# A change to a kernel

A Trainium2 kernel in Tile for eight cores. Each change is traced through the code before it is run; then its result is given, and at the end why.

## The inputs

From the reference program:

~~~python
kernel_name = 'mk_adj_ffn_d2_adj_r2_8b69b6'
~~~

The reference program's inputs, by name, type and shape, before any split over the cores:

~~~text
x: bfloat16 [32, 256, 128]
adj: bfloat16 [256, 256]
L0_gnn_bias_in: bfloat16 [256, 128]
L0_gnn_bias_out: bfloat16 [256, 128]
L0_gnn_gate_w_in: bfloat16 [128, 1]
L0_gnn_gate_b_in: bfloat16 [256, 1]
L0_gnn_gate_w_out: bfloat16 [128, 1]
L0_gnn_gate_b_out: bfloat16 [256, 1]
L0_gnn_loop_gate: bfloat16 [128, 1]
L0_ffn_U_i: bfloat16 [128, 128]
L0_ffn_V_i: bfloat16 [128, 128]
L0_ffn_b_i: bfloat16 [128]
L0_ffn_U_f: bfloat16 [128, 128]
L0_ffn_V_f: bfloat16 [128, 128]
L0_ffn_b_f: bfloat16 [128]
L0_ffn_U_c: bfloat16 [128, 128]
L0_ffn_V_c: bfloat16 [128, 128]
L0_ffn_b_c: bfloat16 [128]
L0_ffn_U_o: bfloat16 [128, 128]
L0_ffn_V_o: bfloat16 [128, 128]
L0_ffn_b_o: bfloat16 [128]
L1_gnn_W1: bfloat16 [256, 128]
L1_gnn_b1: bfloat16 [256]
L1_gnn_g1: bfloat16 [256]
L1_gnn_be1: bfloat16 [256]
L1_gnn_W2: bfloat16 [128, 256]
L1_gnn_b2: bfloat16 [128]
L1_gnn_g2: bfloat16 [128]
L1_gnn_be2: bfloat16 [128]
L1_ffn_Wg: bfloat16 [128, 8]
L1_ffn_bg: bfloat16 [8]
L1_ffn_W1: bfloat16 [8, 128, 512]
L1_ffn_b1: bfloat16 [8, 512]
L1_ffn_W2: bfloat16 [8, 512, 128]
L1_ffn_b2: bfloat16 [8, 128]
~~~

## The kernel

This version passes the check below.

~~~python
from contextlib import ExitStack
import concourse.bass as bass
import concourse.tile as tile
from concourse import mybir
from concourse.libnrt import PhysicalAddress, get_dma_mask_from_physical, logical_to_physical_core_id
from concourse.masks import make_identity
F32 = mybir.dt.float32
BF = mybir.dt.bfloat16
U32 = mybir.dt.uint32
ACT = mybir.ActivationFunctionType
ALU = mybir.AluOpType
AX = mybir.AxisListType
BYHAND = {mybir.EngineType.PE, mybir.EngineType.Activation, mybir.EngineType.DVE, mybir.EngineType.Pool}
L = 8
WARM = 20
G = 2
LNEXP = "natural_log_exp_and_others"
ARS = "abs_reciprocal_sqrt_and_small"
def input_shard_spec():
    return {"x": (("core_a", "core_b", "hbm"), None, None)}
def kernel(tc, ins, outs):
    nc = tc.nc
    out = outs[0]
    x = ins["x"]
    K = 256 // L
    N = K
    B = 4
    S2 = L // 2
    groups = [list(range(8))]
    with (
        tc.sbuf_pool(name="cst", bufs=1) as cp,
        tc.sbuf_pool(name="wrk", bufs=3) as wp,
        tc.sbuf_pool(name="bigp", bufs=1) as bp,
    ):
        ident = cp.tile([128, 128], BF, name="ident")
        make_identity(nc, ident[:])
        x_tm = cp.tile([128, 4, 2, 128], BF, name="x_tm")
        adj = cp.tile([128, 2, 256], BF, name="adj")
        w3k = cp.tile([128, 3], BF, name="w3k")
        gbb = cp.tile([128, 2, 2], BF, name="gbb")
        bias = cp.tile([128, 2, 2, 128], BF, name="bias")
        for c, eng in ((0, nc.sync), (1, nc.scalar)):
            eng.dma_start(out=x_tm[:, 2 * c:2 * c + 2].rearrange("p b h d -> p b (h d)"),
                          in_=x[2 * c:2 * c + 2, :, :].rearrange("b (p h) d -> p b (h d)", h=2))
        for i, nm in enumerate(("L0_gnn_gate_w_in", "L0_gnn_gate_w_out", "L0_gnn_loop_gate")):
            nc.sync.dma_start(out=w3k[:, i:i + 1], in_=ins[nm][:, :])
        nc.sync.dma_start(out=adj[:].rearrange("p h m -> p (h m)"), in_=ins["adj"][:, :].rearrange("(p h) m -> p (h m)", h=2))
        for i, nm in enumerate(("L0_gnn_gate_b_in", "L0_gnn_gate_b_out")):
            nc.sync.dma_start(out=gbb[:, i], in_=ins[nm][:, :].rearrange("(p h) o -> p (h o)", h=2))
        for i, nm in enumerate(("L0_gnn_bias_in", "L0_gnn_bias_out")):
            nc.sync.dma_start(out=bias[:, i].rearrange("p h d -> p (h d)"), in_=ins[nm][:, :].rearrange("(p h) d -> p (h d)", h=2))
        Uw = cp.tile([128, 3, 128], BF, name="Uw")
        Vw = cp.tile([128, 3, 128], BF, name="Vw")
        br = cp.tile([128, 128], BF, name="br")
        nc.gpsimd.memset(br[:], 0.0)
        for gi, gn in enumerate("cio"):
            nc.sync.dma_start(out=Uw[:, gi], in_=ins["L0_ffn_U_" + gn][:, :])
        for gi, gn in enumerate("cio"):
            nc.sync.dma_start(out=br[gi:gi + 1], in_=ins["L0_ffn_b_" + gn][:].rearrange("(o p) -> o p", o=1))
        for gi, gn in enumerate("cio"):
            nc.sync.dma_start(out=Vw[:, gi], in_=ins["L0_ffn_V_" + gn][:, :])
        rowB = cp.tile([48, 128], BF, name="rowB")
        for r0, n, ap in (
            (0, 2, ins["L1_gnn_g1"][:].rearrange("(r c) -> r c", c=128)),
            (2, 2, ins["L1_gnn_be1"][:].rearrange("(r c) -> r c", c=128)),
            (4, 1, ins["L1_gnn_g2"][:].rearrange("(r c) -> r c", c=128)),
            (5, 1, ins["L1_gnn_be2"][:].rearrange("(r c) -> r c", c=128)),
            (6, 32, ins["L1_ffn_b1"][:, :].rearrange("e (t c) -> (e t) c", c=128)),
        ):
            nc.sync.dma_start(out=rowB[r0:r0 + n, :], in_=ap)
        w1n = cp.tile([128, 2, 128], BF, name="w1n")
        nc.sync.dma_start(out=w1n[:], in_=ins["L1_gnn_W1"][:, :].rearrange("(h p) d -> p h d", p=128))
        w2n = cp.tile([128, 256], BF, name="w2n")
        nc.sync.dma_start(out=w2n[:], in_=ins["L1_gnn_W2"][:, :])
        wg = cp.tile([128, 8], BF, name="wg")
        nc.sync.dma_start(out=wg[:], in_=ins["L1_ffn_Wg"][:, :])
        bg = cp.tile([128, 8], BF, name="bg")
        nc.sync.dma_start(out=bg[:], in_=ins["L1_ffn_bg"][:].rearrange("(o e) -> o e", o=1).to_broadcast([128, 8]))
        eb2 = cp.tile([128, 128], BF, name="eb2")
        wdb = cp.tile([128, 8, 128], BF, name="wdb")
        ew1 = cp.tile([128, 8, 512], BF, name="ew1")
        ew2 = cp.tile([128, 8, 4, 128], BF, name="ew2")
        for e in range(0, 8, 4):
            nc.sync.dma_start(out=ew1[:, e:e + 4], in_=ins["L1_ffn_W1"][e:e + 4].rearrange("e d h -> d e h"))
            nc.sync.dma_start(out=ew2[:, e:e + 4], in_=ins["L1_ffn_W2"][e:e + 4].rearrange("e (t p) d -> p (e t) d", p=128))
        cmat = cp.tile([128, 128], BF, name="cmat")
        ocol = cp.tile([128, 1], BF, name="ocol")
        nc.vector.memset(ocol[:], 1.0 / 128)
        ones1 = cp.tile([128, 1], BF, name="ones1")
        nc.vector.memset(ones1[:], 1.0)
        omat = cp.tile([128, 128], BF, name="omat")
        nc.vector.memset(omat[:], 1.0 / 128)
        thr1 = cp.tile([128, 1], BF, name="thr1")
        nc.vector.memset(thr1[:], -(2.0 ** -14))
        epsc = cp.tile([128, 2], F32, name="epsc")
        nc.vector.memset(epsc[:, 0:1], 1e-5)
        nc.vector.memset(epsc[:, 1:2], 1.0)
        nc.scalar.preload_act_table_set(LNEXP)
        mhalf = cp.tile([128, 2], F32, name="mhalf")
        nc.gpsimd.memset(mhalf[:], -0.5)
        def rsq(dst, src):
            nc.scalar.activation(dst, src, ACT.Ln, bias=epsc[:, 0:1])
            nc.scalar.activation(dst, dst, ACT.Exp, scale=-0.5)
        def ars(dst, src):
            return nc.scalar.activation(dst, src, ACT.Abs_reciprocal_sqrt, bias=epsc[:, 0:1])
        x1T = bp.tile([128, 4, 2, 128], BF, name="x1T")
        x2T = bp.tile([128, 4, 2, 128], BF, name="x2T")
        hs = bp.tile([128, B, L, N], BF, name="hs")
        xls = bp.tile([128, B, L, N], BF, name="xls")
        sel = cp.tile([128, 3, N], BF, name="sel")
        nc.gpsimd.tensor_copy(sel[:], ident[:, 0:3].unsqueeze(2).to_broadcast([128, 3, N]))
        colsB = cp.tile([128, 48], F32, name="colsB")
        AhT = cp.tile([128, 2, 256], BF, name="AhT")
        w1T = cp.tile([128, 256], BF, name="w1T")
        w2T = cp.tile([128, 2, 128], BF, name="w2T")
        def spin(ps, n):
            for _ in range(n):
                nc.tensor.matmul(ps, lhsT=ident[:], rhs=x_tm[:, 0:2].rearrange("p b h d -> p (b h d)"), start=True, stop=True)
        with tc.psum_pool(name="psA", bufs=4) as pa, tc.psum_pool(name="psL", bufs=1) as pl, tc.sbuf_pool(name="lst", bufs=2) as lp:
            def pbank(shape, dt=F32):
                return pa.tile(shape, dt, name="pb", tag="pb")
            def xj(t, j):
                return t[:, j // 2, j % 2]
            gsls = [slice(2 * g, 2 * g + 2) for g in range(G)]
            adjT = cp.tile([128, 2, 256], BF, name="adjT")
            adjs = adj[:].rearrange("p h (q r) -> p h r q", r=2)
            xT = bp.tile([128, 8, 128], BF, name="xT")
            w3c = cp.tile([128, 3], BF, name="w3c")
            gb = cp.tile([128, 2, 3], F32, name="gb")
            nc.gpsimd.memset(gb[:], 0.0)
            nc.gpsimd.tensor_copy(gb[:, :, 0], gbb[:, 0])
            nc.gpsimd.tensor_copy(gb[:, :, 1], gbb[:, 1])
            st = wp.tile([128, 8, 6], F32, name="st")
            mv = wp.tile([128, 8, 2], F32, name="mv")
            rstd = wp.tile([128, 8], F32, name="rstd")
            nbias = wp.tile([128, 2, 4], F32, name="nbias")
            xn = bp.tile([128, 4, 2, 128], BF, name="xn")
            zg = [wp.tile([128, 2, 2, 3], F32, name=f"zg{g}") for g in range(G)]
            sg = [wp.tile([128, 2, 2, 3], F32, name=f"sg{g}") for g in range(G)]
            gs = [wp.tile([128, 2, 2], F32, name=f"gs{g}") for g in range(G)]
            x1 = bp.tile([128, 4, 2, 128], BF, name="x1")
            xl = bp.tile([128, 4, 2, 128], BF, name="xl")
            pxt = pbank([128, 8, 128], BF)
            pgp = pbank([128, 3, 32])
            pgs = [pgp[:, 1 + g, 0:16].rearrange("p (q c) -> p q c", c=4) for g in range(G)]
            pw = pgp[:, 0, 0:3]
            def stats(dst, agg, src, g):
                for q in range(4):
                    nc.vector.bn_stats(dst[:, q], xj(src, 4 * g + q))
                for q in range(4):
                    nc.vector.bn_aggr(agg[:, q], dst[:, q])
            def norm_tiles(dst, src, mvx, r, g, qs):
                for q in qs:
                    nc.vector.tensor_scalar(xj(dst, 4 * g + q), xj(src, 4 * g + q), mvx[:, q, 0:1], r[:, q:q + 1], ALU.subtract, ALU.mult)
            def norm_act(dst, src, mvx, r, g, qs):
                for q in qs:
                    nc.scalar.activation(xj(dst, 4 * g + q), xj(src, 4 * g + q), ACT.Identity, bias=nbias[:, g, q:q + 1], scale=r[:, q:q + 1])
            def nb(mvx, r, g):
                nc.vector.scalar_tensor_tensor(nbias[:, g], mvx[:, :, 0], -1.0, r, ALU.mult, ALU.mult)
            def zgate(g):
                nc.vector.tensor_tensor(zg[g][:].rearrange("p b h c -> p (b h) c"), pgs[g][:, :, 0:3],
                                        rstd[:, 4 * g:4 * g + 4].unsqueeze(2).to_broadcast([128, 4, 3]), ALU.mult)
                nc.vector.tensor_tensor(zg[g][:].rearrange("p b h c -> p b (h c)"), zg[g][:].rearrange("p b h c -> p b (h c)"),
                                        gb[:].rearrange("p h c -> p (h c)").unsqueeze(1).to_broadcast([128, 2, 6]), ALU.add)
            def agg_mm(g):
                p = pbank([128, 2, 2, 128])
                for nh in range(2):
                    for mh in range(2):
                        nc.tensor.matmul(p[:, nh], lhsT=adjT[:, mh, nh * 128:(nh + 1) * 128], rhs=xn[:, gsls[g], mh],
                                         start=(mh == 0), stop=(mh == 1))
                return p
            def sv(g, c):
                return sg[g][:, :, :, c].unsqueeze(3).to_broadcast([128, 2, 2, 128])
            def v_in(g, v):
                for b2 in range(2):
                    nc.gpsimd.tensor_tensor(v[:, b2], bias[:, 0], sg[g][:, b2, :, 0].unsqueeze(2).to_broadcast([128, 2, 128]), ALU.mult)
            def v_out(g, v):
                for b2 in range(2):
                    for h in range(2):
                        nc.scalar.activation(v[:, b2, h], bias[:, 1, h], ACT.Copy, scale=sg[g][:, b2, h, 1:2])
            def ln2(g):
                st2 = wp.tile([128, 4, 6], F32, name="st2")
                mv2 = wp.tile([128, 4, 2], F32, name="mv2")
                rstd2 = wp.tile([128, 4], F32, name="rstd2")
                stats(st2[:], mv2[:], x1, g)
                rsq(rstd2[:], mv2[:, :, 1])
                return mv2, rstd2
            def xl_T(g):
                pt = pbank([128, 2, 2, 128], BF)
                for q in range(4):
                    nc.tensor.transpose(pt[:, q // 2, q % 2], xj(xl, 4 * g + q), ident[:])
                return pt
            def xl_evac(g, pt, engs):
                for b2 in range(2):
                    dst = xls[:, 2 * g + b2].rearrange("p (s h) k -> p h k s", h=2)
                    src = pt[:, b2].rearrange("p h (k s) -> p h k s", s=S2)
                    if engs[b2] == "v":
                        nc.vector.tensor_copy(dst, src)
                    else:
                        nc.scalar.copy(dst, src)
            hw = cp.tile([128, 2, B, N], BF, name="hw")
            hst = cp.tile([128, B, N], BF, name="hst")
            cst = cp.tile([128, B, N], F32, name="cst")
            d0 = cp.tile([128, B, N, 2], F32, name="d0")
            io = cp.tile([128, B, 2, N, 2], F32, name="io")
            so = cp.tile([128, B, N, 2], F32, name="so")
            tnc = cp.tile([128, B, N], F32, name="tnc")
            for t in (hw, hst, cst, d0, io, so):
                nc.gpsimd.memset(t[:], 0.0)
            v = [[wp.tile([128, 2, 2, 128], BF, name=f"v{g}_{i}") for i in range(4)] for g in range(G)]
            order = ExitStack()
            order.enter_context(tc.manual_schedule(engines=BYHAND))
            nc.vector.tensor_scalar(cmat[:], ident[:], -1.0 / 128, None, ALU.add)
            for j in range(8):
                nc.tensor.transpose(pxt[:, j, :], xj(x_tm, j), ident[:])
            nc.tensor.matmul(pw, lhsT=cmat[:], rhs=w3k[:], start=True, stop=True)
            for g in range(G):
                stats(st[:, 4 * g:4 * g + 4], mv[:, 4 * g:4 * g + 4], x_tm, g)
                nc.scalar.copy(xT[:, 4 * g:4 * g + 4], pxt[:, 4 * g:4 * g + 4])
                if g == 0:
                    rsq(rstd[:, 0:4], mv[:, 0:4, 1])
            nc.scalar.copy(w3c[:], pw)
            rsq(rstd[:, 4:8], mv[:, 4:8, 1])
            for g in range(G):
                for q in range(4):
                    nc.tensor.matmul(pgs[g][:, q, 0:3], lhsT=xT[:, 4 * g + q, :], rhs=w3c[:], start=True, stop=True)
            pta = pbank([128, 2, 256], BF)
            for mh in range(2):
                for nh in range(2):
                    nc.tensor.transpose(pta[:, mh, nh * 128:(nh + 1) * 128], adjs[:, nh, mh], ident[:])
            norm_tiles(xn, x_tm, mv[:, 0:4], rstd[:, 0:4], 0, range(3))
            nb(mv[:, 4:8], rstd[:, 4:8], 1)
            zgate(0)
            zgate(1)
            nc.scalar.activation(sg[0][:], zg[0][:], ACT.Exp, scale=-1.0)
            norm_tiles(xn, x_tm, mv[:, 0:4], rstd[:, 0:4], 0, (3,))
            nc.scalar.activation(sg[1][:], zg[1][:], ACT.Exp, scale=-1.0)
            nc.scalar.copy(adjT[:], pta[:])
            norm_act(xn, x_tm, mv[:, 4:8], rstd[:, 4:8], 1, (0,))
            def sgr(g):
                nc.vector.tensor_scalar(sg[g][:], sg[g][:], 1.0, None, ALU.add)
                nc.vector.reciprocal(sg[g][:], sg[g][:])
                nc.vector.tensor_tensor(gs[g][:], sg[g][:, :, :, 0], sg[g][:, :, :, 1], ALU.add)
            sgr(0)
            v_in(0, v[0][0])
            v_out(0, v[0][1])
            ps = [pbank([128, 2, 2, 128])]
            spin(ps[0][:].rearrange("p b h d -> p (b h d)"), 3)
            pav = [agg_mm(0)]
            spin(ps[0][:].rearrange("p b h d -> p (b h d)"), 1)
            for k, i in enumerate((0, 1)):
                nc.tensor.matmul(ps[0][:], lhsT=ident[:], rhs=v[0][i][:], start=(k == 0), stop=True, skip_group_check=True)
            nc.vector.tensor_tensor(v[0][2][:], xn[:, gsls[0]], sv(0, 2), ALU.mult)
            sgr(1)
            norm_tiles(xn, x_tm, mv[:, 4:8], rstd[:, 4:8], 1, (1, 2, 3))
            pav.append(agg_mm(1))
            v_in(1, v[1][0])
            nc.gpsimd.tensor_tensor(v[1][2][:], xn[:, gsls[1]], sv(1, 2), ALU.mult)
            v_out(1, v[1][1])
            for b2 in range(2):
                for h in range(2):
                    nc.vector.scalar_tensor_tensor(v[0][3][:, b2, h], pav[0][:, h, b2], gs[0][:, b2, h:h + 1], v[0][2][:, b2, h], ALU.mult, ALU.add)
            for b2 in range(2):
                for h in range(2):
                    nc.scalar.activation(v[1][3][:, b2, h], pav[1][:, h, b2], ACT.Copy, scale=gs[1][:, b2, h:h + 1])
            ps.append(pbank([128, 2, 2, 128]))
            for b2 in range(2):
                nc.tensor.matmul(ps[0][:, b2], lhsT=ident[:], rhs=v[0][3][:, b2], start=False, stop=True, skip_group_check=True)
            for k, i in enumerate((1, 0, 3, 2)):
                nc.tensor.matmul(ps[1][:], lhsT=ident[:], rhs=v[1][i][:], start=(k == 0), stop=(k == 3))
            def x1_of(g):
                nc.vector.scalar_tensor_tensor(x1[:, gsls[g]], ps[g][:], 0.0, x_tm[:, gsls[g]], ALU.max, ALU.add)
            x1_of(0)
            l0 = ln2(0)
            x1_of(1)
            nb(l0[0], l0[1][:], 0)
            norm_act(xl, x1, *l0, 0, (0, 1))
            l1 = ln2(1)
            nc.scalar.preload_act_table_set("sigmoid_and_others")
            norm_tiles(xl, x1, *l0, 0, (2, 3))
            pt0 = xl_T(0)
            norm_tiles(xl, x1, *l1, 1, range(4))
            xl_evac(0, pt0, "aa")
            xl_evac(1, xl_T(1), "vv")
            def gx(p, b, s, a):
                nc.tensor.matmul(p[:, :, a], lhsT=br[:], rhs=sel[:, :, a], start=True, stop=True)
                for gi in range(3):
                    nc.tensor.matmul(p[:, gi, a], lhsT=Uw[:, gi], rhs=xls[:, b, s, 0:N - a.start], start=False, stop=True, skip_group_check=True)
            def gh(p, hin, a):
                for gi in range(3):
                    nc.tensor.matmul(p[:, gi, a], lhsT=Vw[:, gi], rhs=hin[:, a], start=False, stop=True, skip_group_check=True)
            def gact(p, b, a):
                nc.scalar.activation(d0[:, b, a, 1], p[:, 0, a], ACT.Tanh)
                nc.scalar.activation(io[:, b, :, a, 0], p[:, 1:3, a], ACT.Sigmoid)
            def scan(b, a):
                nc.vector.tensor_tensor_scan(so[:, b, a].rearrange("p n t -> p (n t)"), d0[:, b, a].rearrange("p n t -> p (n t)"),
                                             io[:, b, 0, a].rearrange("p n t -> p (n t)"), 0.0, ALU.mult, ALU.add)
                nc.scalar.activation(tnc[:, b, a], so[:, b, a, 1], ACT.Tanh)
            def hout(b, h, a, wout):
                nc.vector.tensor_tensor(h[:, a], io[:, b, 1, a, 0], tnc[:, b, a], ALU.mult)
                if wout:
                    nc.gpsimd.tensor_tensor(io[:, b, 0, :, 1], h, so[:, b, :, 1], ALU.mult)
            def x2_add(eng, b, s0, s1):
                eng.tensor_tensor(
                    x2T[:, b].rearrange("p h (k s) -> p h k s", s=S2)[:, :, :, s0:s1],
                    hs[:, b].rearrange("p (s h) k -> p h k s", h=2)[:, :, :, s0:s1],
                    x1T[:, b].rearrange("p h (k s) -> p h k s", s=S2)[:, :, :, s0:s1], ALU.add)
            steps = [(-(i // L), i % L) if i < 0 else (0, i) for i in range(-WARM, L)]
            deg = wp.tile([128, 2], F32, name="deg")
            dg = wp.tile([128, 2, 128], F32, name="dg")
            dgs = wp.tile([128, 2], F32, name="dgs")
            dinv = cp.tile([128, 2], F32, name="dinv")
            An = wp.tile([128, 2, 256], BF, name="An")
            anT = wp.tile([128, 2, 256], F32, name="anT")
            w1c = wp.tile([128, 2, 128], BF, name="w1c")
            wm = wp.tile([128, 2], F32, name="wm")
            gpm = cp.tile([128, 2, 3], F32, name="gpm")
            def prep_pool():
                av = anT[:].rearrange("p h (q r) -> p h r q", r=2)
                nc.gpsimd.memset(eb2[:], 0.0)
                nc.sync.dma_start(out=eb2[0:8], in_=ins["L1_ffn_b2"][:, :])
                yield
                nc.gpsimd.memset(wdb[:, :, 8:128], 0.0)
                yield
                nc.gpsimd.tensor_copy(anT[:], adj[:])
                yield
                for h in range(2):
                    nc.gpsimd.tensor_tensor(av[:, h, h], av[:, h, h], ident[:], ALU.add)
                    yield
                    nc.gpsimd.tensor_tensor(dg[:, h], adjs[:, h, h], ident[:], ALU.mult)
                    yield
            def prep():
                for g in range(G):
                    pt = pbank([128, 4, 128], BF)
                    for q in range(4):
                        nc.tensor.transpose(pt[:, q], xj(x1, 4 * g + q), ident[:])
                    for b in range(2):
                        nc.vector.tensor_copy(x1T[:, 2 * g + b], pt[:, 2 * b:2 * b + 2])
                        yield
                for h in range(2):
                    nc.vector.tensor_reduce(deg[:, h:h + 1], adj[:, h], AX.X, ALU.add)
                    yield
                nc.vector.tensor_reduce(dgs[:], dg[:], AX.X, ALU.add)
                pcs = pbank([128, 2])
                for mh in range(2):
                    for nh in range(2):
                        nc.tensor.matmul(pcs[:, mh:mh + 1], lhsT=adjs[:, nh, mh], rhs=ones1[:], start=(nh == 0), stop=(nh == 1))
                yield
                nc.vector.tensor_tensor(deg[:], deg[:], pcs[:], ALU.add)
                nc.vector.scalar_tensor_tensor(deg[:], deg[:], 1.0, dgs[:], ALU.add, ALU.subtract)
                nc.gpsimd.tensor_tensor(dinv[:], deg[:], mhalf[:], ALU.pow)
                yield
                pc2 = pbank([128, 48], BF)
                nc.tensor.transpose(pc2[:, 0:38], rowB[0:38, :], ident[0:38, 0:38])
                nc.vector.tensor_copy(colsB[:, 0:38], pc2[:, 0:38])
                nc.vector.tensor_copy(gpm[:, 0, 0:2], pc2[:, 0:2])
                nc.vector.tensor_copy(gpm[:, 0, 2:3], pc2[:, 4:5])
                yield
                nc.vector.tensor_reduce(wm[:], w1n[:], AX.X, ALU.add)
                yield
                nc.vector.tensor_scalar(wm[:], wm[:], 1.0 / 128, None, ALU.mult)
                for h in range(2):
                    nc.vector.tensor_scalar(w1c[:, h], w1n[:, h], wm[:, h:h + 1], None, ALU.subtract)
                yield
                pt = pbank([128, 4, 128], BF)
                for h in range(2):
                    nc.tensor.transpose(pt[:, h], w1c[:, h], ident[:])
                    nc.tensor.transpose(pt[:, 2 + h], w2n[:, h * 128:(h + 1) * 128], ident[:])
                nc.vector.tensor_scalar(An[:, 0], anT[:, 0], dinv[:, 0:1], None, ALU.mult)
                yield
                nc.vector.tensor_copy(w1T[:].rearrange("p (h c) -> p h c", h=2), pt[:, 0:2])
                nc.vector.tensor_copy(w2T[:], pt[:, 2:4])
                yield
                nc.vector.tensor_scalar(An[:, 1], anT[:, 1], dinv[:, 1:2], None, ALU.mult)
                yield
                Ans = An[:].rearrange("p h (q r) -> p h r q", r=2)
                pt = pbank([128, 2, 256], BF)
                for mh in range(2):
                    for nh in range(2):
                        nc.tensor.transpose(pt[:, mh, nh * 128:(nh + 1) * 128], Ans[:, nh, mh], ident[:])
                yield
                for mh in range(2):
                    nc.vector.tensor_scalar(AhT[:, mh], pt[:, mh], dinv[:, mh:mh + 1], None, ALU.mult)
                nc.vector.tensor_scalar(gpm[:, 1], gpm[:, 0], -1.0, None, ALU.mult)
            chunks, pool_chunks = prep(), prep_pool()
            pss = [pl.tile([128, 3, N], F32, name=f"ps{b}") for b in range(B)]
            slots = [(idx, b, s, slice(q, N)) for idx, (q, s) in enumerate(steps) for b in range(B)]
            T = len(slots)
            def hbuf(idx, b):
                if idx >= WARM:
                    return hs[:, b, steps[idx][1]]
                return hst[:, b] if idx == WARM - 1 else hw[:, idx % 2, b]
            def s_gx(k):
                if k < T:
                    idx, b, s, a = slots[k]
                    gx(pss[b], b, s, a)
            def s_gact(k):
                if k < T:
                    idx, b, s, a = slots[k]
                    gact(pss[b], b, a)
            def s_hout(k):
                idx, b, s, a = slots[k]
                hout(b, hbuf(idx, b), a, k + B < T)
                if idx == WARM - 1:
                    nc.gpsimd.tensor_copy(cst[:, b], so[:, b, :, 1])
                if k + B < T:
                    gh(pss[b], hbuf(idx, b), slots[k + B][3])
            adds = [(b, i, i + 1) for i in range(3) for b in range(B)]
            for k in range(2):
                s_gx(k)
                s_gact(k)
            for k in (2, 3, 4):
                s_gx(k)
            for k in range(T):
                idx, b, s, a = slots[k]
                scan(b, a)
                if k:
                    s_hout(k - 1)
                s_gact(k + 2)
                s_gx(k + B + 1)
                if b == B - 1:
                    next(pool_chunks, None)
                    if idx < WARM:
                        next(chunks, None)
                if idx >= WARM + 2 and b % 2 == 0 and adds and adds[0][2] * 2 <= idx - WARM:
                    x2_add(nc.vector, *adds.pop(0))
            s_hout(T - 1)
            for ad in adds:
                x2_add(nc.vector, *ad)
            for _ in chunks:
                pass
            nc.scalar.preload_act_table_set(ARS)
            order.close()
        def exchange(mine, every):
            with tc.collective(replica_groups=groups, shared_outs=[every], sems=1) as cc:
                (recv,) = cc.sems
                cc.remote_dma_broadcast_einops(every, mine, remote_sem=recv, repeat="R p f -> S p R f")
                cc.wait_inc(recv, 16, acquire=[every])
        acc = bp.tile([128, 8, 128], F32, name="acc")
        x2f = x2T[:].rearrange("p b h q -> p (b h q)")
        t3 = [bp.tile([128, 512], BF, name=f"t3_{c}") for c in range(2)]
        with (
            tc.psum_pool(name="psC", bufs=1) as pd,
            tc.psum_pool(name="psC2", bufs=4) as pc_,
        ):
            h1 = [[pd.tile([128, 2, 256], F32, name=f"h1_{i}{c}") for c in range(2)] for i in range(2)]
            tup = wp.tile([128, 2, 3], F32, name="tup")
            nc.gpsimd.memset(tup[:], 1.0)
            sq = bp.tile([128, 4, 2, 128], BF, name="sq")
            mu2 = wp.tile([128, 2, 8], F32, name="mu2")
            rs2 = wp.tile([128, 8], F32, name="rs2")
            ysb = [bp.tile([128, 2, 256], BF, name=f"ysb{b}") for b in range(4)]
            stb = wp.tile([128, 2, 2, 6], F32, name="stb")
            okf = wp.tile([1, 1], U32, name="okf")
            chk = bp.tile([128, 2, 2, B, N], F32, name="chk")
            chs = bp.tile([128, 2, 2, B, N], BF, name="chs")
            nc.gpsimd.memset(chk[:], 0.0)
            def local_c(s0, check=False):
                for g in range(2):
                    if s0 == S2 - 1:
                        nc.vector.tensor_tensor(
                            x2T[:, 2 * g:2 * g + 2].rearrange("p b h (k s) -> p b h k s", s=S2)[:, :, :, :, s0],
                            hs[:, 2 * g:2 * g + 2].rearrange("p b (s h) k -> p b h k s", h=2)[:, :, :, :, s0],
                            x1T[:, 2 * g:2 * g + 2].rearrange("p b h (k s) -> p b h k s", s=S2)[:, :, :, :, s0], ALU.add)
                    else:
                        for b in (2 * g, 2 * g + 1):
                            x2_add(nc.vector, b, s0, S2)
                for g in range(2):
                    nc.vector.tensor_tensor(sq[:, 2 * g:2 * g + 2], x2T[:, 2 * g:2 * g + 2], x2T[:, 2 * g:2 * g + 2], ALU.mult)
                pv = pc_.tile([128, 2, 8], F32, name="pv", tag="pb")
                pys = []
                def py_mm(b):
                    py = pc_.tile([128, 2, 256], F32, name="py", tag="pb")
                    for h in range(2):
                        nc.tensor.matmul(py[:, h], lhsT=x2T[:, b, h], rhs=w1T[:], start=True, stop=True)
                    pys.append(py)
                def pv_mm(src, i):
                    for j in range(8):
                        nc.tensor.matmul(pv[:, i, j:j + 1], lhsT=src[:, j // 2, j % 2], rhs=ocol[:], start=True, stop=True)
                pv_mm(x2T, 0)
                py_mm(0)
                pv_mm(sq, 1)
                py_mm(1)
                py_mm(2)
                nc.vector.tensor_copy(mu2[:, 0], pv[:, 0])
                nc.vector.tensor_tensor(mu2[:, 1], mu2[:, 0], mu2[:, 0], ALU.mult)
                nc.vector.tensor_tensor(rs2[:], pv[:, 1], mu2[:, 1], ALU.subtract)
                ars(rs2[:], rs2[:])
                py_mm(3)
                for b in (0, 2):
                    for h in range(2):
                        nc.vector.tensor_scalar(ysb[b][:, h], pys[b][:, h], rs2[:, 2 * b + h:2 * b + h + 1], None, ALU.mult)
                        nc.scalar.activation(ysb[b + 1][:, h], pys[b + 1][:, h], ACT.Copy, scale=rs2[:, 2 * b + h + 2:2 * b + h + 3])
                for c in range(2):
                    for i in range(2):
                        for b in (2 * c, 2 * c + 1):
                            for h in range(2):
                                nc.tensor.matmul(h1[i][c][:, b % 2], lhsT=ysb[b][:, h, i * 128:(i + 1) * 128], rhs=AhT[:, h],
                                                 start=(h == 0), stop=(h == 1))
                        if c == 0 and i == 0 and check:
                            pk = check_sum1()
                        nc.vector.bn_stats(stb[:, i, c], h1[i][c][:])
                        if c == 0 and i == 0 and check:
                            check_sum2(pk)
                for i in range(2):
                    nc.vector.bn_aggr(tup[:, i, 1:3], stb[:, i].rearrange("p a c -> p (a c)"))
            def check_sq():
                hend, cend = hs[:, :, L - 1, 0:N - 1], so[:, :, 0:N - 1, 1]
                nc.gpsimd.tensor_tensor(chk[:, 0, 0, :, 1:N], hend, hst[:, :, 1:N], ALU.subtract)
                nc.gpsimd.tensor_tensor(chk[:, 0, 1, :, 1:N], cend, cst[:, :, 1:N], ALU.subtract)
                nc.gpsimd.tensor_copy(chk[:, 1, 0, :, 1:N], hend)
                nc.gpsimd.tensor_copy(chk[:, 1, 1, :, 1:N], cend)
                nc.gpsimd.tensor_tensor(chs[:], chk[:], chk[:], ALU.mult)
            def check_sum1():
                pk = pc_.tile([1, 2 * B * N], F32, name="pk", tag="pb")
                nc.tensor.matmul(pk[:], lhsT=ones1[:], rhs=chs[:, 0].rearrange("p a g n -> p (a g n)"), start=True, stop=False)
                nc.tensor.matmul(pk[:], lhsT=thr1[:], rhs=chs[:, 1].rearrange("p a g n -> p (a g n)"), start=False, stop=True)
                return pk
            def check_sum2(pk):
                tot = wp.tile([1, 1], F32, name="tot")
                nc.vector.tensor_reduce(tot[:], pk[:], AX.X, ALU.add)
                nc.vector.tensor_scalar(okf[:], tot[:], 0.0, None, ALU.is_le)
            def ok():
                return nc.values_load(okf[0:1, 0:1], min_val=0, max_val=1)
            def repass():
                nc.gpsimd.tensor_copy(hst[:, :, 1:N], hs[:, :, L - 1, 0:N - 1])
                nc.gpsimd.tensor_copy(cst[:, :, 1:N], so[:, :, 0:N - 1, 1])
                nc.gpsimd.tensor_tensor(io[:, :, 0, :, 1], hst[:], cst[:], ALU.mult)
                hc = [hst[:, b] for b in range(B)]
                a = slice(0, N)
                for s in range(L):
                    for b in range(B):
                        p = pc_.tile([128, 3, N], F32, name="ps", tag="pb")
                        gx(p, b, s, a)
                        gh(p, hc[b], a)
                        gact(p, b, a)
                        scan(b, a)
                    hc = [hs[:, b, s] for b in range(B)]
                    for b in range(B):
                        hout(b, hc[b], a, s < L - 1)
            check_sq()
            with tc.manual_schedule(engines=BYHAND):
                local_c(S2 - 1, True)
            with tc.If(ok() == 0, preferred_fallthrough_block=False):
                repass()
                check_sq()
                check_sum2(check_sum1())
                with tc.If(ok() == 0, preferred_fallthrough_block=False):
                    with tc.For_i(0, K - 1):
                        repass()
                local_c(0)
            order = ExitStack()
            order.enter_context(tc.manual_schedule(engines={mybir.EngineType.PE}))
            warm = wp.tile([128, 1], F32, name="warm")
            ars(warm[:], tup[:, 0, 2:3])
            ev1 = wp.tile([128, 8, 6], F32, name="ev1")
            exchange(tup[:].rearrange("p a c -> p (a c)"), ev1[:])
            mvb = wp.tile([128, 2, 2], F32, name="mvb")
            for i in range(2):
                nc.vector.bn_aggr(mvb[:, i], ev1[:, :, 3 * i:3 * i + 3])
            r1 = wp.tile([128, 2], F32, name="r1")
            sc1 = wp.tile([128, 2, 2], F32, name="sc1")
            sh1 = wp.tile([128, 2], F32, name="sh1")
            ars(r1[:], mvb[:, :, 1])
            nc.vector.tensor_tensor(sc1[:], r1[:].unsqueeze(1).to_broadcast([128, 2, 2]), gpm[:, :, 0:2], ALU.mult)
            nc.vector.scalar_tensor_tensor(sh1[:, 0:1], mvb[:, 0, 0:1], sc1[:, 1, 0:1], colsB[:, 2:3], ALU.mult, ALU.add)
            nc.vector.scalar_tensor_tensor(sh1[:, 1:2], mvb[:, 1, 0:1], sc1[:, 0, 1:2], colsB[:, 3:4], ALU.mult, ALU.subtract)
            hr = [[bp.tile([128, 2, 256], BF, name=f"hr{i}{c}") for c in range(2)] for i in range(2)]
            for c in range(2):
                nc.scalar.activation(hr[0][c][:], h1[0][c][:], ACT.Relu, bias=sh1[:, 0:1], scale=sc1[:, 0, 0:1])
                nc.vector.tensor_scalar(hr[1][c][:], h1[1][c][:], sc1[:, 0, 1:2], sh1[:, 1:2], ALU.mult, ALU.max)
            po = []
            stc = wp.tile([128, 2, 6], F32, name="stc")
            for c in range(2):
                p = pc_.tile([128, 2, 2, 128], F32, name="po", tag="pb")
                for i in range(2):
                    nc.tensor.matmul(p[:], lhsT=w2T[:, i], rhs=hr[i][c][:], start=(i == 0), stop=(i == 1))
                nc.vector.bn_stats(stc[:, c], p[:].rearrange("p b h q -> p (b h q)"))
                po.append(p)
            for c in range(2):
                pa2 = pc_.tile([128, 4, 128], F32, name="pa2", tag="pb")
                for j4 in range(4):
                    nc.tensor.matmul(pa2[:, j4], lhsT=x2f[:, (4 * c + j4) * 128:(4 * c + j4 + 1) * 128], rhs=ident[:],
                                     start=(j4 == 0), stop=True, skip_group_check=True)
                nc.scalar.copy(acc[:, 4 * c:4 * c + 4], pa2[:])
            tu2 = wp.tile([128, 3], F32, name="tu2")
            nc.gpsimd.memset(tu2[:], 1.0)
            nc.vector.bn_aggr(tu2[:, 1:3], stc[:].rearrange("p a c -> p (a c)"))
            ev2 = wp.tile([128, 8, 3], F32, name="ev2")
            exchange(tu2[:], ev2[:])
            mvc = wp.tile([128, 2], F32, name="mvc")
            nc.vector.bn_aggr(mvc[:], ev2[:].rearrange("p a c -> p (a c)"))
            r2 = wp.tile([128, 1], F32, name="r2")
            sc2 = wp.tile([128, 2], F32, name="sc2")
            sh2 = wp.tile([128, 1], F32, name="sh2")
            ars(r2[:], mvc[:, 1:2])
            nc.vector.tensor_tensor(sc2[:], r2[:].to_broadcast([128, 2]), gpm[:, :, 2], ALU.mult)
            nc.vector.scalar_tensor_tensor(sh2[:], mvc[:, 0:1], sc2[:, 1:2], colsB[:, 5:6], ALU.mult, ALU.add)
            nc.vector.tensor_scalar(t3[0][:], po[0][:].rearrange("p b h q -> p (b h q)"), sc2[:, 0:1], sh2[:], ALU.mult, ALU.add)
            nc.scalar.activation(t3[1][:], po[1][:].rearrange("p b h q -> p (b h q)"), ACT.Identity, bias=sh2[:], scale=sc2[:, 0:1])
        every = [bp.tile([128, 8, 256], BF, name=f"every{b}") for b in range(4)]
        obs = [every[b][:, 0].rearrange("p (j d) -> p j d", j=2) for b in range(4)]
        wd = bp.tile([128, 8, 8], F32, name="wd")
        xn4f = bp.tile([128, 1024], BF, name="xn4")
        with (
            tc.psum_pool(name="psM2", bufs=4) as pm2,
            tc.psum_pool(name="psM", bufs=2) as pm,
            tc.sbuf_pool(name="moe", bufs=3) as mp,
        ):
            wdT = wp.tile([128, 8, 128], BF, name="wdT")
            sq2 = bp.tile([128, 1024], BF, name="sq2")
            rs3 = bp.tile([128, 1024], F32, name="rs3")
            iot = cp.tile([128, 8], F32, name="iot")
            nc.gpsimd.iota(iot[:], [[1, 8]], base=0, channel_multiplier=0, allow_small_or_imprecise_dtypes=True)
            def norm():
                pxs = [pm2.tile([128, 512], F32, name="pxe", tag="pm2") for _ in range(2)]
                pvs = [pm2.tile([128, 512], F32, name="pve", tag="pm2") for _ in range(2)]
                for c in range(2):
                    nc.tensor.matmul(pxs[c][:], lhsT=cmat[:], rhs=x2f[:, 512 * c:512 * c + 512], start=True, stop=False)
                spin(pvs[0][:], 4)
                for c in range(2):
                    nc.tensor.matmul(pxs[c][:], lhsT=cmat[:], rhs=t3[c][:], start=False, stop=True)
                nc.scalar.activation(sq2[:, 0:512], pxs[0][:], ACT.Square)
                nc.scalar.activation(sq2[:, 512:1024], pxs[1][:], ACT.Square)
                spin(pvs[0][:], 2)
                for c in range(2):
                    sl = slice(512 * c, 512 * c + 512)
                    nc.tensor.matmul(pvs[c][:], lhsT=omat[:], rhs=sq2[:, sl], start=True, stop=True)
                    la = ars(rs3[:, sl], pvs[c][:])
                    nc.vector.tensor_tensor(xn4f[:, sl], pxs[c][:], rs3[:, sl], ALU.mult)
                with tc.issue_after(la.ins):
                    nc.scalar.preload_act_table_set("gelu_and_others")
            def gating():
                plg = pm2.tile([128, 8, 8], F32, name="plg", tag="pm2")
                for j in range(8):
                    nc.tensor.matmul(plg[:, j], lhsT=xn4f[:, j * 128:(j + 1) * 128], rhs=wg[:], start=True, stop=True)
                lg = wp.tile([128, 8, 8], F32, name="lg")
                nc.vector.tensor_tensor(lg[:], plg[:], bg[:].unsqueeze(1).to_broadcast([128, 8, 8]), ALU.add)
                m8 = wp.tile([128, 8, 8], F32, name="m8")
                i8 = wp.tile([128, 8, 8], U32, name="i8")
                for j in range(8):
                    nc.vector.max(m8[:, j], lg[:, j])
                for j in range(8):
                    nc.vector.max_index(i8[:, j], m8[:, j], lg[:, j])
                if8 = wp.tile([128, 8, 2], F32, name="if8")
                nc.vector.tensor_copy(if8[:], i8[:, :, 0:2])
                w12 = wp.tile([128, 8, 2], F32, name="w12")
                nc.vector.tensor_tensor(w12[:, :, 0], m8[:, :, 0], m8[:, :, 1], ALU.subtract)
                nc.scalar.activation(w12[:, :, 0], w12[:, :, 0], ACT.Tanh, scale=0.5)
                nc.vector.tensor_scalar(w12[:, :, 1], w12[:, :, 0], -0.5, 0.5, ALU.mult, ALU.add)
                nc.vector.tensor_scalar(w12[:, :, 0], w12[:, :, 0], 0.5, 0.5, ALU.mult, ALU.add)
                eq = wp.tile([128, 8, 8], F32, name="eq")
                iob = iot[:].unsqueeze(1).to_broadcast([128, 8, 8])
                for t in range(2):
                    dst = wd if t == 0 else eq
                    nc.vector.tensor_tensor(dst[:], iob, if8[:, :, t].unsqueeze(2).to_broadcast([128, 8, 8]), ALU.is_equal)
                    nc.vector.tensor_tensor(dst[:], dst[:], w12[:, :, t].unsqueeze(2).to_broadcast([128, 8, 8]), ALU.mult)
                nc.vector.tensor_tensor(wd[:], wd[:], eq[:], ALU.add)
                nc.vector.tensor_copy(wdb[:, :, 0:8], wd[:])
            def wd_T():
                pwt = pm2.tile([128, 8, 128], BF, name="pwt", tag="pm2")
                for j in range(8):
                    nc.tensor.transpose(pwt[:, j], wdb[:, j], ident[:])
                nc.vector.tensor_copy(wdT[:], pwt[:])
            def to_acc(c, lhs, rhs):
                pac = pm2.tile([128, 4, 128], F32, name="pac", tag="pm2")
                for j4 in range(4):
                    nc.tensor.matmul(pac[:, j4], lhsT=lhs(j4), rhs=rhs, start=(j4 == 0), stop=True, skip_group_check=True)
                nc.vector.tensor_tensor(acc[:, c * 4:c * 4 + 4], acc[:, c * 4:c * 4 + 4], pac[:], ALU.add)
            def mm1(e, t, o, n, hsb):
                p = pm.tile([128, 1024], F32, name="pm1", tag="pm1")
                if e == 0 and t == 0:
                    spin(p[:, 0:512], 4)
                for c in range(0, n, 512):
                    w = min(512, n - c)
                    nc.tensor.matmul(p[:, c:c + w], lhsT=ew1[:, e, t * 128:(t + 1) * 128], rhs=xn4f[:, o + c:o + c + w], start=True, stop=True)
                nc.scalar.activation(hsb[:, t, 0:n], p[:, 0:n], ACT.Gelu, bias=colsB[:, 6 + e * 4 + t:7 + e * 4 + t])
            def mm2(e, t, o, n, hsb, p2):
                nj = n // 128
                if t == 0:
                    p2 += [pm2.tile([128, min(4, nj - k), 128], F32, name="pm2", tag="pm2") for k in range(0, nj, 4)]
                for j in range(nj):
                    nc.tensor.matmul(p2[j // 4][:, j % 4], lhsT=hsb[:, t, j * 128:(j + 1) * 128], rhs=ew2[:, e, t],
                                     start=(t == 0 and j % 4 == 0), stop=True, skip_group_check=True)
                for j in range(nj) if t == 3 else ():
                    jj = o // 128 + j
                    dst = obs[jj // 2][:, jj % 2] if e == 7 else acc[:, jj]
                    nc.vector.scalar_tensor_tensor(dst, p2[j // 4][:, j % 4], wd[:, jj, e:e + 1], acc[:, jj], ALU.mult, ALU.add)
            norm()
            work = [(e, 0, 1024) for e in range(5)] + [(e, 0, 768) for e in (5, 6, 7)] + [(e, 768, 256) for e in (5, 6, 7)]
            todo = []
            for e, o, n in work:
                hsb = mp.tile([128, 4, n], BF, name=f"hsb{n}")
                p2 = []
                for t in range(4):
                    mm1(e, t, o, n, hsb)
                    if e == 0 and t == 0:
                        gating()
                    if e == 0 and t in (1, 2):
                        to_acc(t - 1, lambda j: t3[t - 1][:, j * 128:(j + 1) * 128], ident[:])
                    if e == 1 and t == 2:
                        wd_T()
                    if e == 2 and t < 2:
                        to_acc(t, lambda j: wdT[:, 4 * t + j], eb2[:])
                    todo.append((e, t, o, n, hsb, p2))
                    if len(todo) > 2:
                        mm2(*todo.pop(0))
            for m in todo:
                mm2(*m)
            order.close()
        ov = out[:, :, :].rearrange("(r b) (p h) d -> p r b (h d)", r=8, h=2)
        with tc.collective(replica_groups=groups, shared_outs=[t[:, 1:8] for t in every], sems=4) as cc:
            for arm in tc.SwitchCoreId([mybir.EngineType.Pool, mybir.EngineType.SP]):
                rank = arm.logical % 8
                def phys(r):
                    return logical_to_physical_core_id(arm.logical - rank + r, arm.node_id_4, trn_type="TRN2")
                def mask(r):
                    return get_dma_mask_from_physical(phys(r), phys(0))
                if rank == 0:
                    cc.wait_entry_barrier(synchronizes=[])
                    total = sum(mask(r).bit_count() for r in range(1, 8))
                    for b in range(4):
                        cc.wait_inc(cc.sems[b], total, acquire=[every[b][:, 1:8]])
                        nc.sync.dma_start(out=ov[:, :, b], in_=every[b][:])
                else:
                    dst = PhysicalAddress.from_phys(phys(0), node_id=arm.pa.node_id)
                    for b in range(4):
                        cc.remote_dma(every[b][:, rank], every[b][:, 0], remote_sem=cc.sems[b], pid=dst.pnc,
                                      routing_id=arm.pa.rid, dma_engine_mask=mask(rank))
~~~

## The check

Each version is built for the chip and then run in the instruction-level simulator with its race detector on. The run must end, and the outputs must be finite and agree with the reference within bounds. A version can fail by a data race, a semaphore race, a deadlock, NaN or inf, wrong values, a read of memory that it has not written, or a refusal by the build. The simulator fills memory that was never written with NaN and refuses most reads of bytes that still belong to an earlier tile. Tile gives a tile its slot at its first write; tiles of one tag take their slots in the order in which the code first writes them, while other ready work may be reordered; a deadlock over slots is found when the kernel is built. The race detector takes semaphore waits and drains, with what follows from them, as order. Queue order serves between TensorE's matmuls and transposes, except in the row-tile case below; on another engine it does not order a compute instruction's write after an earlier compute instruction's read, whatever the distance. It also counts as data races, when nothing orders them, two engines on one PSUM bank and 32-partition quadrant, reads included; two matmuls from different row tiles of one tiling mode into one bank and quadrant; and two Pool instructions in which different Q7 cores both read or both write the same 16 partitions, the cores being counted from each operand's start partition. A wait on an engine's compute instruction covers its earlier compute instructions. Most reads of SBUF or PSUM bytes last written under another tensor's name are refused, padding included.

## Change 1, to the kernel above

~~~diff
--- before.py
+++ after.py
@@ -398,6 +398,9 @@
                 if k < T:
                     idx, b, s, a = slots[k]
                     gact(pss[b], b, a)
+            def s_scan(k):
+                idx, b, s, a = slots[k]
+                scan(b, a)
             def s_hout(k):
                 idx, b, s, a = slots[k]
                 hout(b, hbuf(idx, b), a, k + B < T)
@@ -406,25 +409,33 @@
                 if k + B < T:
                     gh(pss[b], hbuf(idx, b), slots[k + B][3])
             adds = [(b, i, i + 1) for i in range(3) for b in range(B)]
-            for k in range(2):
+            def side(idx):
+                if idx < WARM:
+                    next(chunks, None)
+                elif adds and adds[0][2] * 2 <= idx - WARM:
+                    x2_add(nc.vector, *adds.pop(0))
+            for k in range(B):
                 s_gx(k)
                 s_gact(k)
-            for k in (2, 3, 4):
-                s_gx(k)
-            for k in range(T):
-                idx, b, s, a = slots[k]
-                scan(b, a)
-                if k:
-                    s_hout(k - 1)
-                s_gact(k + 2)
-                s_gx(k + B + 1)
-                if b == B - 1:
-                    next(pool_chunks, None)
-                    if idx < WARM:
-                        next(chunks, None)
-                if idx >= WARM + 2 and b % 2 == 0 and adds and adds[0][2] * 2 <= idx - WARM:
-                    x2_add(nc.vector, *adds.pop(0))
-            s_hout(T - 1)
+            for idx in range(len(steps)):
+                k = B * idx
+                s_gx(k + 4)
+                s_gx(k + 5)
+                s_scan(k)
+                s_scan(k + 1)
+                s_scan(k + 2)
+                s_hout(k)
+                s_gx(k + 6)
+                s_scan(k + 3)
+                s_hout(k + 1)
+                s_gx(k + 7)
+                side(idx)
+                s_hout(k + 2)
+                side(idx) if idx >= WARM else None
+                s_hout(k + 3)
+                for b in range(B):
+                    s_gact(k + B + b)
+                next(pool_chunks, None)
             for ad in adds:
                 x2_add(nc.vector, *ad)
             for _ in chunks:
~~~

### Trace

1. Hunks in order.
 - Hunk one adds `s_scan(k)`, which touches `so`, `d0`, `io` and `tnc` of sequence b.
 - Hunk two adds `side(idx)`. It advances `chunks` (tiles of tag `pb`, `x1T`, `deg`, `dgs`, `dinv`, `AhT` and others) during warm-up, and pops `adds` (`x2T`) later.
 - The prologue now issues `s_gx` and `s_gact` for k = 0..3 instead of gx 0..4 and gact 0..1.
 - The slot loop becomes one trip per step: gx, scan, hout interleaved, `side(idx)` before `s_hout(k + 2)`, four gacts, and `next(pool_chunks, None)` last. The final `s_hout(T - 1)` is folded in.

2. Sizes. `steps` runs over `range(-20, 8)`, so there are 28 steps and T = 112. The q values are 3 for four steps, 2 for eight, 1 for eight and 0 for eight. Trip idx covers slots 4·idx to 4·idx+3. On trip 27, k = 108: `s_gx(112)` to `s_gx(115)` and the gacts fall under `if k < T`, and `s_scan(111)` is the last valid slot. No index runs over.

3. Is every PSUM group opened before its recurrent part is added? Slot k+4 shares `pss[b]` with slot k.
 - Trip 0: the prologue's `gact(0)` reads `pss[0]`, then `s_gx(4)` restarts it with `start=True`. `s_hout(0)` then issues `gh(pss[0], ..., slots[4][3])` with `start=False`.
 - gx(5) precedes hout(1), gx(6) precedes hout(2), and gx(7) precedes hout(3).
 - Within gx, the `br` matmul covers all three gates over `a` before the Uw and Vw additions. Its start clears the written bits of the whole bank, but earlier results in that bank were already read by gact.
 Each `pss` tile has its own bank, so another sequence's start cannot clear it. The groups are whole.

4. Does gact overwrite values still needed? `s_gact(k + 4)` writes `d0[:, b, a, 1]` and `io[:, b, :, a, 0]`. The scan of slot k and `hout`'s read of `io[:, b, 1, a, 0]` are both issued earlier in the same trip. The Pool product in hout writes `io[:, b, 0, :, 1]`, a different last index, and the next scan comes afterwards in the program. These cross-engine dependencies are between printed tile accesses, for which the semaphores are generated. This place closes.

5. State at the warm-up boundary, idx 19, k = 76. `s_hout` writes `hst[:, b]` and copies `so[:, b, :, 1]` to `cst`. The scans of step 20 come in the next trip, so `cst` keeps the warm-up end. Column 0 is still the memset zero, because q = 1. The `hw` buffer of parity idx%2 is read by gh in the trip that writes it and rewritten two trips later. No change of value.

6. The residual adds. At idx 22 the test is `1 * 2 <= 2`, and `side` runs twice, popping (0,0,1) and (1,0,1). Idx 23 pops b = 2 and 3, idx 24 and 25 take i = 1, and idx 26 and 27 take i = 2. The i = 2 adds need hs steps 4 and 5, which are idx 24 and 25, complete in program order by trip 26. All twelve are popped, and each reads finished `hs`.

7. Could slots or queues deadlock? The `pb` tiles are created by `chunks` in the same sequence as before, and each is consumed inside the generator. In trip 0 the PE order is gx4, gx5, gh0, gx6, gh1, gx7, then the first transposes. gx6 and gx7 wait only for prologue gacts, and gh waits for a hout whose scan and tanh were issued earlier. Every wait points backwards in program order, so no cycle is visible.

8. The two generators were formerly advanced with `next(pool_chunks, None)` first and `next(chunks, None)` second. The order is now reversed. Does `prep` read anything that `prep_pool` writes? It reads `dg` (`nc.vector.tensor_reduce(dgs[:], dg[:], AX.X, ALU.add)`) and `anT`.
 - `prep_pool` advances: 1 `eb2`, 2 `wdb`, 3 `anT` copy, 4 `av` h=0, 5 `dg[:, 0]`, 6 `av` h=1, 7 `dg[:, 1]`.
 - `prep` advances: 1 to 4 `x1T` copies, 5 `deg` h=0, 6 `deg` h=1, 7 the `dgs` reduction over all of `dg[:]` and the `pcs` matmuls.

9. By hand with the new order. At the end of trip 5, six advances of each have happened: `dg[:, 0]` was written in trip 4, and `dg[:, 1]` has not been. In trip 6, `side(6)` makes the seventh advance of `chunks`, emitting the reduction over `[128, 2, 128]`. Only after the four gacts does the seventh `next(pool_chunks, None)` emit `nc.gpsimd.tensor_tensor(dg[:, 1], ...)`. Before the change, trip 6 wrote `dg[:, 1]` just ahead of the read, with no slack.

10. Does anything else fill `dg[:, 1]`? `dg = wp.tile([128, 2, 128], F32, name="dg")` has no memset, and its only writes are the two in `prep_pool`. The dependency tracker orders accesses as traced, so the later Pool write becomes a write after the read, and no semaphore can place it earlier. The reduction therefore reads 512 bytes per partition that were never written. If values flowed on, `dgs[:, 1]` would be NaN, then `deg`, `dinv`, `AhT`.

11. The other shared tile: `anT` is first read by `An[:, 0]` at `prep` advance 12, in trip 11. Its last Pool write is advance 6, in trip 5. That one has room. `eb2` and `wdb` are read only in the later MoE part.

12. Weighing. The recurrence, PSUM groups and residual adds hold. The swapped generator order makes the Vector reduction of `dg` precede the only write of its second half on every schedule. The first thing met should be that read of unwritten memory. NaN further on is its consequence, and is the less likely label. The forecast is a failure by reading never-written data.

Verdict before the run: it reads memory that it has not written, or goes out of bounds (chance of passing: 3 in 100).

### Result

The version read memory that it had not written, or went out of bounds.

~~~text
concourse.bass_interp.WorkerFailure: Worker process crashed during simulation: 1 (exit code 1), 2 (exit code 1), 3 (exit code 1), 4 (exit code 1), 5 (exit code 1), 6 (exit code 1), 7 (exit code 1), 8 (exit code 1)
Worker 1 raised RuntimeError: Attempt to read data for sbuf tensor dg_404 (id: 79) accessed memory that's partially uninitialized
(The other workers' errors are in this exception's `raised`, and on stderr.)
~~~

## Trying a fix

Step 9 found it: the tensor `dg_404` in worker 1's message is the tile `dg`, partially uninitialized because `dg[:, 1]` comes after its reduction. A repair can put `prep_pool`'s seventh advance before `prep`'s; one advance ahead of the loop keeps the other Pool pieces at trip ends.

~~~diff
--- before.py
+++ after.py
@@ -418,4 +418,5 @@
                 s_gx(k)
                 s_gact(k)
+            next(pool_chunks, None)
             for idx in range(len(steps)):
                 k = B * idx
~~~

With one advance before the loop, the end of trip 5 makes the seventh and writes `dg[:, 1]`; the reduction comes in trip 6, so both halves are traced first and a wait can join the engines. `anT` also finishes one trip earlier. The only added risk is the early `eb2` memset and its load, which no earlier reader needs. A race or wrong value hidden behind the first stop remains possible but unlikely. Chance of passing: 92 in 100.

The patched version passed the check.

The run confirms that one advance ahead of the loop puts the write of `dg[:, 1]` before its reduction; the patched version was not run on a chip. The patch cures the fault: the new step order stays, and the reduction keeps its place in trip 6. Every Pool piece now comes one trip earlier, and the first, the `eb2` memset and load, stands ahead of trip 0 and so no longer at a trip end. The code shows no other place to mend.

## Why change 1 failed

The rule is that a read can wait only for a write issued before it in the program; a write issued later is ordered behind the read. Before the change, the protection of `dg[:, 1]` was the call order in the slot loop, where `next(pool_chunks, None)` stood just before `next(chunks, None)`.

A chip would be harmed (not run): the reduction would take whatever bytes lay there, and the wrong diagonal sum would pass through `deg` and `dinv` into `AhT`.

The trace in hindsight. Step 9 decided it, by counting both generators to advance 7 in trip 6; step 10 added that nothing else fills `dg[:, 1]`.

The patched version keeps the new loop body unchanged and passed the check, so no second fault showed there in the PSUM groups, overwrites, warm-up boundary, adds or slots.

To carry over. When two generators that share a tile are advanced from a reordered loop, count the advances of each up to every shared write and read, and check that each write is still issued before its read, within the same trip or an earlier one.
